# A change to a kernel

A Trainium2 kernel in raw Bass. Each change is traced through the code before it is run; then its result is given, and at the end why.

## The kernel

This version passes the check below. Parts that the changes do not touch are left out, as marked.

~~~python
import concourse.bass as bass
from concourse import mybir
from contextlib import ExitStack
F32 = mybir.dt.float32
F32R = mybir.dt.float32r
ALU = mybir.AluOpType
ACT = mybir.ActivationFunctionType
AX = mybir.AxisListType
P = 128
B, S, D = 8, 512, 128
TILES = S // P
NT = B * TILES
H, DH = 16, 64
PAIRS = H // 2
# ... lines 15 to 21 left out
E, HID = 8, 512
HT = HID // P
# ... lines 24 to 26 left out
AHEAD = 1
# ... lines 28 to 34 left out
def split_lo(nc, lo, src, hi):
    return nc.vector.tensor_tensor(lo, src, hi.bitcast(F32), ALU.subtract)
def product(nc, out, w, x, start=True, stop=True):
    (wh, wl), (xh, xl) = w, x
    nc.tensor.matmul(out, wl, xh, start=start, stop=False)
    nc.tensor.matmul(out, wh, xh, start=False, stop=False)
    return nc.tensor.matmul(out, wh, xl, start=False, stop=stop)
def prob_d2_kernel(nc, x, kern, wo0, w_r, w_k, w_v, mu_r, mu_k, wq1, wk1, wv1, wo1, gamma, beta,
# ... lines 43 to 45 left out
    with ctx:
# ... lines 47 to 54 left out
        ident = sb("ident", [P, P])
# ... lines 56 to 63 left out
        B1_T = sb("B1_T", [P, (E + 1) * HT])
# ... lines 65 to 75 left out
        MH = sb1("MH", [P, 2, PAIRS, P], F32R)
        ML = sb1("ML", [P, 2, PAIRS, P], F32R)
        WVH = sb1("WVH", [P, H * DH], F32R)
        WVL = sb1("WVL", [P, H * DH], F32R)
        WO = sb1("WO", [P, PAIRS, D])
        WR_T = sb1("WR_T", [P, 3, P])
        def batch(b):
            return XH[:, bass.ds(b * S, S)], XL[:, bass.ds(b * S, S)]
        PS = ctx.enter_context(nc.psum_tensor("PS", [P, 8, 512], F32))
        with ExitStack() as st:
            def tb(name, shape, dt=F32):
                return st.enter_context(nc.sbuf_tensor(name, shape, dt))
# ... lines 88 to 90 left out
            WQT = tb("WQT", [P, PAIRS, P])
            WKT = tb("WKT", [P, PAIRS, P])
# ... lines 93 to 97 left out
            RAWB1 = tb("RAWB1", [E * HT, P])
# ... lines 99 to 106 left out
            with nc.Block() as block:
# ... lines 108 to 114 left out
                def _(sp):
# ... lines 116 to 120 left out
                    wo_v = wo0[0].rearrange("(d j s) m -> s d j m", j=PAIRS, s=2)
                    for s in range(2):
                        load(WO[DH * s:DH * (s + 1), :, :], wo_v[s])
                    for k, w in enumerate((w_r, w_k, w_v, wv1, wo1)):
# ... lines 125 to 132 left out
                    for k, w in enumerate((gamma, beta)):
# ... lines 134 to 138 left out
                def _(pool):
                    link = Links(pool, g_links)
                    link(nc.gpsimd.memset(ident[:], 0.0))
                    link(nc.gpsimd.affine_select(out=ident[:], in_=ident[:], compare_op=ALU.not_equal, fill=1.0,
# ... lines 143 to 157 left out
                    nc.gpsimd.tensor_tensor(centre[:], ident[:], block_mean[:], ALU.subtract).then_inc(consts, 1)
                @block.tensor
                def _(pe):
                    pe.wait_ge(consts, 1)
                    pe.wait_ge(loaded, LOADS)
                    for k in range(3):
                        nc.tensor.transpose(PS[:, 0, k * P:(k + 1) * P], RAW[:, k, :], ident[:])
                    for k in range(2):
                        nc.tensor.transpose(PS[:, 1, k * P:(k + 1) * P], RAW[:, 3 + k, :], ident[:])
                    nc.tensor.transpose(PS[:, 1, 256:256 + E], RAWR[:], ident[0:E, 0:E])
                    nc.tensor.transpose(PS[:, 1, 288:288 + E * HT], RAWB1[:], ident[0:E * HT, 0:E * HT])
                    nc.tensor.transpose(PS[:, 1, 352:352 + E], RAWB2[:], ident[0:E, 0:E])
                    for f in range(2 * FT):
                        nc.tensor.matmul(PS[:, 2, f * P:(f + 1) * P], RAW1[:, f, :], centre[:], start=True, stop=True)
                    for w, bank in ((WQS, 3), (WKS, 5)):
                        for j in range(PAIRS):
                            last = nc.tensor.transpose(PS[:, bank + j // 4, (j % 4) * P:(j % 4 + 1) * P],
                                                       w[:, 2 * j:2 * j + 2, :].rearrange("p s d -> p (s d)"), ident[:])
                    last.then_inc(transposed, 1)
                    pe.wait_ge(copied, 2)
                    for s in range(2):
                        for j in range(PAIRS):
# ... lines 180 to 184 left out
                def _(dve):
# ... lines 186 to 194 left out
                    link(nc.vector.tensor_copy(WVH[:], WVS[:]))
                    split_lo(nc, WVL[:], WVS[:], WVH[:])
# ... lines 197 to 202 left out
                    nc.vector.memset(B1_T[:, E * HT:], 0.0)
                    nc.vector.memset(B2_T[:, E:], 0.0)
                    nc.vector.tensor_copy(B1_T[:, 0:E * HT], PS[:, 1, 288:288 + E * HT])
# ... lines 206 to 212 left out
                    m = PS[:, 0:4, :].rearrange("p a n -> p (a n)").rearrange("p (s j n) -> p s j n", s=2, j=PAIRS)
# ... lines 214 to 232 left out
        def layernorm_stage(tag, with_router):
            with ExitStack() as st:
                def tb(name, shape, dt=F32):
                    return st.enter_context(nc.sbuf_tensor(name + tag, shape, dt))
                def tsem(name):
                    return st.enter_context(nc.semaphore(name + tag))
# ... lines 239 to 243 left out
                normed, turned, stored, kept, logits, shifted, expd = map(
                    tsem, ("normed", "turned", "stored", "kept", "logits", "shifted", "expd"))
                with nc.Block() as block:
# ... lines 247 to 259 left out
                    def _(pe):
                        with pe.Fori(0, B // 2) as b0_half:
                            for p in range(2):
                                b = 2 * b0_half + p
                                pe.wait_ge(normed, b + 1)
                                for t in range(TILES):
                                    last = nc.tensor.transpose(PS[:, p, t * P:(t + 1) * P], XS[:, p, t, :], ident[:])
# ... lines 267 to 276 left out
                    def _(dve):
# ... lines 278 to 283 left out
                        with dve.Fori(0, B // 2) as b0_half:
                            for p in range(2):
                                b = 2 * b0_half + p
                                if with_router:
                                    dve.wait_ge(logits, b0_half * 2 + AHEAD)
# ... lines 289 to 291 left out
                                                                   MEAN[:, bass.ds(tok, 1)], RSTD[:, bass.ds(tok, 1)],
                                                                   ALU.subtract, ALU.mult)
                                last.then_inc(normed, 1)
                            for p in range(2):
                                b = 2 * b0_half + p
                                inner = Links(dve, v_links, before + b)
                                dve.wait_ge(kept, b + 1)
                                hi, lo = batch(b)
                                inner(nc.vector.tensor_copy(hi, XT[:, p, :]))
                                split_lo(nc, lo, XT[:, p, :], hi)
                        if with_router:
                            link.n = before + B
                            dve.wait_ge(logits, B + AHEAD)
                            lg = PS[:, 2, 0:NT * E].rearrange("p (t e) -> p t e", e=E)
                            wide = LX[:].unsqueeze(2).broadcast_to([P, NT, E])
                            link(nc.vector.tensor_reduce(LX[:], lg, AX.X, ALU.max))
                            nc.vector.tensor_tensor(LG[:], lg, wide, ALU.subtract).then_inc(shifted, 1)
                            dve.wait_ge(expd, 1)
                            link(nc.vector.tensor_reduce(LX[:], LG[:], AX.X, ALU.add))
                            link(nc.vector.reciprocal(LX[:], LX[:]))
                            for b in range(B):
                                nc.vector.tensor_tensor(SC[:, :, b * E:(b + 1) * E], LG[:, b * TILES:(b + 1) * TILES, :],
                                                        LX[:, b * TILES:(b + 1) * TILES].unsqueeze(2).broadcast_to([P, TILES, E]),
                                                        ALU.mult)
                    if with_router:
                        @block.sync
                        def _(sp):
                            sp.sem_inc(logits, AHEAD)
        layernorm_stage("1", False)
        with ExitStack() as st:
            def tb(name, shape, dt=F32):
                return st.enter_context(nc.sbuf_tensor(name, shape, dt))
            def tsem(name):
                return st.enter_context(nc.semaphore(name))
            GH = tb("GH", [P, 2, 2, S], F32R)
# ... lines 327 to 333 stand in the diff
            RSUM = tb("RSUM", [P, 2, 2])
            RINV = tb("RINV", [P, 2, 2])
            s_ready = tsem("s_ready")
            max_ready = tsem("max_ready")
            exp_ready = tsem("exp_ready")
            inv_ready = tsem("inv_ready")
            p_ready = tsem("p_ready")
            t_ready = tsem("t_ready")
            ta_copied = tsem("ta_copied")
            tb_copied = tsem("tb_copied")
            ga_ready = tsem("ga_ready")
# ... lines 345 to 352 stand in the diff
            o_copied = tsem("o_copied")
            wo_ready = tsem("wo_ready")
            added = tsem("added")
            zeros = tsem("zeros")
            gh_ready = tsem("gh_ready")
            norm_begun = tsem("norm_begun")
            with nc.Block() as block:
                @block.tensor
                def _(pe):
                    def scores(n, par, i, b):
                        if i == 0:
                            pe.wait_ge(ga_copied, n + 1)
                            pe.wait_ge(gb_copied, n + 1)
                        for s in range(2):
                            last = product(nc, PS[:, 2 * (i % 2) + s, :],
                                           (GH[:, par, s, i * P:(i + 1) * P], GL[:, par, s, i * P:(i + 1) * P]), batch(b))
                        last.then_inc(s_ready, 1)
                    def project_a(n, pair, b):
# ... lines 371 to 384 stand in the diff
                        pe.wait_ge(ta_copied, c + 1 + AHEAD)
                        pe.wait_ge(tb_copied, c + 1 + AHEAD)
                        for s in range(2):
                            for t in range(TILES):
                                last = nc.tensor.transpose(PS[:, 4 + s, t * P:(t + 1) * P], PR[:, par, s, t * P:(t + 1) * P],
                                                           ident[:])
                        last.then_inc(t_ready, 1)
                    def outputs(n, par, tiles):
                        if tiles[0] == 0:
                            pe.wait_ge(ta_copied, 4 * n + 5 + AHEAD)
                            pe.wait_ge(tb_copied, 4 * n + 5 + AHEAD)
                            pe.wait_ge(v_copied, n + 1 + AHEAD)
                        for t in tiles:
                            for s in range(2):
                                last = nc.tensor.matmul(PS[DH * s:DH * (s + 1), 7, :], V[:, par, t, DH * s:DH * (s + 1)],
                                                        PT[:, par, s, t, :], start=(t == 0), stop=(t == TILES - 1),
                                                        skip_group_check=True)
                        if tiles[-1] == TILES - 1:
                            last.then_inc(o_ready, 1)
                    def project_out(n, pair):
                        pe.wait_ge(o_copied, n + 2)
                        nc.tensor.matmul(PS[:, 6, :], WO[:, pair, :], OT[:], start=True, stop=True).then_inc(wo_ready, 1)
# ... lines 407 to 415 stand in the diff
                            par, nxt = h % 2, (h + 1) % PAIRS
# ... lines 417 to 428 stand in the diff
                            scores(n, par, 2, b)
# ... lines 430 to 438 stand in the diff
                    pe.wait_ge(v_copied, n + 1 + AHEAD)
                    outputs(n - 1, 1, range(TILES))
                    pe.wait_ge(added, n + AHEAD)
                    project_out(n - 1, PAIRS - 1)
                @block.vector
                def _(dve):
                    def row_max(c, par):
                        dve.wait_ge(s_ready, c + 1)
                        nc.vector.tensor_reduce(NMAX[:, par, :], PS[:, 2 * par:2 * par + 2, :], AX.X, ALU.max,
                                                negate=True).then_inc(max_ready, 1)
                    def invert(c, par):
                        dve.wait_ge(exp_ready, c + 1)
                        nc.vector.reciprocal(RINV[:, par, :], RSUM[:, par, :]).then_inc(inv_ready, 1)
                    def copy_turned(c, par, i):
                        dve.wait_ge(t_ready, c + 2)
                        nc.vector.tensor_copy(PT[:, par, 0, :, i * P:(i + 1) * P],
                                              PS[:, 4, :].rearrange("p (t q) -> p t q", q=P)).then_inc(ta_copied, 1)
# ... lines 456 to 464 stand in the diff
                    def accumulate(n, block_at, first):
                        dve.wait_ge(wo_ready, n + 2)
                        dve.wait_ge(added, n + 1 + AHEAD)
                        acc = ACCT[:, bass.ds(block_at * S, S)]
                        if first:
                            nc.vector.tensor_copy(acc, PS[:, 6, :]).then_inc(added, 1)
                        else:
                            nc.vector.tensor_tensor(acc, PS[:, 6, :], acc, ALU.add).then_inc(added, 1)
                    dve.sem_inc(ta_copied, AHEAD)
                    dve.sem_inc(added, AHEAD)
# ... lines 475 to 494 stand in the diff
                            copy_o(n - 1)
                            invert(4 * n + 2, 0)
                            copy_turned(4 * n + 1, par, 1)
                            row_max(4 * n + 3, 1)
                            accumulate(n - 1, b if h == 0 else b + 1, h == 1)
                            invert(4 * n + 3, 1)
                            copy_turned(4 * n + 2, par, 2)
                    n = B * PAIRS
                    copy_turned(4 * n - 1, 1, 3)
                    copy_o(n - 1)
                    accumulate(n - 1, B, False)
                @block.scalar
                def _(act):
                    def exps(c, par):
                        act.wait_ge(max_ready, c + 1)
                        for s in range(2):
                            last = nc.scalar.activation(PR[:, par, s, :], PS[:, 2 * par + s, :], ACT.Exp,
                                                        bias=NMAX[:, par, s:s + 1], accum_out=RSUM[:, par, s:s + 1])
                        last.then_inc(exp_ready, 1)
                    def copy_g(n, par, s):
                        act.wait_ge((ga_ready, gb_ready)[s], n + 1)
                        nc.scalar.activation(GH[:, par, s, :], PS[:, 6 + s, :], ACT.Copy).then_inc(gh_ready, 1)
                    def copy_turned(c, par, i):
                        act.wait_ge(t_ready, c + 2)
                        nc.scalar.activation(PT[:, par, 1, :, i * P:(i + 1) * P],
# ... lines 520 to 526 stand in the diff
                    copy_g(0, 0, 0)
                    copy_g(0, 0, 1)
                    copy_v(0, 0)
                    with act.Fori(0, B) as b:
                        for h in range(PAIRS):
                            n = b * PAIRS + h
                            par = h % 2
                            copy_g(n + 1, 1 - par, 0)
                            copy_g(n + 1, 1 - par, 1)
                            exps(4 * n, 0)
                            copy_turned(4 * n - 1, 1 - par, 3)
                            exps(4 * n + 1, 1)
# ... lines 539 to 546 stand in the diff
                def _(pool):
                    def normalise(c, par):
                        pool.wait_ge(inv_ready, c + 1)
                        pool.sem_inc(norm_begun, 1)
                        for s in range(2):
                            last = nc.gpsimd.tensor_scalar(PR[:, par, s, :], PR[:, par, s, :], RINV[:, par, s:s + 1], 1.0,
                                                           ALU.mult, ALU.mult)
                        last.then_inc(p_ready, 1)
                    pool.sem_inc(p_ready, AHEAD)
                    with pool.Fori(0, 2 * B * PAIRS) as c0_half:
                        c0 = 2 * c0_half
                        for p in range(2):
                            normalise(c0 + p, p)
        with ExitStack() as st:
            def tb(name, shape, dt=F32):
                return st.enter_context(nc.sbuf_tensor(name, shape, dt))
            def tsem(name):
                return st.enter_context(nc.semaphore(name))
            XP = tb("XP", [P, 2, S + 1])
            XD = tb("XD", [P, 2, S])
            XR = tb("XR", [P, 2, 2, S])
            R = tb("R", [P, 2, S])
            K = tb("K", [P, 2, S])
            Y = tb("Y", [P, 2, S])
            X1 = tb("X1", [P, 2, TILES, D])
            links, mixed, rk_ready, r_done, k_done, v_ready, y_done, y_turned, x1_done, x1_kept = map(
                tsem, ("links2", "mixed", "rk_ready", "r_done", "k_done", "v2_ready", "y_done", "y_turned", "x1_done", "x1_kept"))
            k_pos = tsem("k_pos")
            with nc.Block() as block:
                @block.vector
                def _(dve):
                    def mix(b, p, base):
                        link = Links(dve, links, base)
                        hi, lo = batch(b)
                        link(nc.vector.tensor_tensor(XP[:, p, 1:S + 1], hi.bitcast(F32), lo.bitcast(F32), ALU.add))
                        link(nc.vector.tensor_tensor(XD[:, p, :], XP[:, p, 1:S + 1], XP[:, p, 0:S], ALU.subtract))
# ... lines 583 to 587 left out
                    def finish(b, p):
                        link = Links(dve, links, 6 + 5 * b)
                        dve.wait_ge(v_ready, b + 1)
# ... lines 591 to 610 left out
                def _(pe):
# ... lines 612 to 617 left out
                    with pe.Fori(0, B // 2) as b0_half:
                        for p in range(2):
# ... lines 620 to 622 left out
                            nc.tensor.matmul(PS[:, 4 + p, :], WR_T[:, 2, :], K[:, p, :], start=True, stop=True).then_inc(v_ready, 1)
                            pe.wait_ge(y_done, b + 1)
                            for t in range(TILES):
                                last = nc.tensor.transpose(PS[:, 6 + p, t * P:(t + 1) * P], Y[:, p, t * P:(t + 1) * P], ident[:])
# ... lines 627 to 641 left out
        with ExitStack() as st:
            def tb(name, shape, dt=F32):
                return st.enter_context(nc.sbuf_tensor(name, shape, dt))
            def tsem(name):
                return st.enter_context(nc.semaphore(name))
# ... lines 647 to 661 left out
            turned, links, gated, stored, cleared = map(tsem, ("sc_turned", "links3", "gated", "gate_stored", "cleared"))
            with nc.Block() as block:
                @block.tensor
                def _(pe):
                    for t in range(TILES):
                        last = nc.tensor.transpose(PS[0:B * E, 0, t * P:(t + 1) * P], SC[:, t, :], ident[:])
# ... lines 668 to 685 left out
                def _(pool):
# ... lines 687 to 696 left out
                    for n, (base, sign) in enumerate(((-HD, 1), (2 * HD - 1, -1))):
# ... lines 698 to 709 left out
            XB = tb("XB", [P, 2, S], F32R)
# ... lines 711 to 714 left out
            QH = tb("QH", [P, FT, S], F32R)
            QL = tb("QL", [P, FT, S], F32R)
            KH = tb("KH", [P, FT, S], F32R)
            KL = tb("KL", [P, FT, S], F32R)
# ... lines 719 to 723 left out
            links, pj_ready, pj_copied, squared, summed, root_done, pj_normed, xb_ready = map(
                tsem, ("links4", "pj_ready", "pj_copied", "squared4", "summed4", "root_done", "pj_normed", "xb_ready"))
            qk_turned, q_ready, k_ready, kh_ready, kl_ready, v_ready, v_copied = map(
                tsem, ("qk_turned", "q_ready", "k_ready", "kh_ready", "kl_ready", "v_ready4", "v_copied4"))
            sc_ready, sq_done, masked, nd_ready, nd_copied, five_ready, five_read = map(
                tsem, ("sc_ready", "sq_done", "masked", "nd_ready", "nd_copied", "five_ready", "five_read"))
            mask_begun, square_begun = map(tsem, ("mask_begun", "square_begun"))
            FIVES = GROUPS + 2
            with nc.Block() as block:
                @block.tensor
                def _(pe):
                    def project(n, t, bank):
                        for k, (x, w) in enumerate(((1, WQKH), (0, WQKH), (0, WQKL))):
                            last = nc.tensor.matmul(PS[:, bank, :], XB[:, x, t * P:(t + 1) * P], w[:].rearrange("p f n -> p (f n)"),
                                                    start=(k == 0), stop=(k == 2))
                        last.then_inc(pj_ready, 1)
                    def turn(m, f, bank):
                        for t in range(TILES):
                            last = nc.tensor.transpose(PS[:, bank, t * P:(t + 1) * P], PJ[:, t, (FT * m + f) * P:(FT * m + f + 1) * P],
                                                       ident[:])
                        last.then_inc(qk_turned, 1)
                    def values():
                        for t in range(TILES):
                            for k, (x, w) in enumerate(((1, WV1H), (0, WV1H), (0, WV1L))):
                                last = nc.tensor.matmul(PS[:, 6, t * P:(t + 1) * P], XB[:, x, t * P:(t + 1) * P], w[:],
                                                        start=(k == 0), stop=(k == 2))
                        last.then_inc(v_ready, 1)
                    def scores(hh, h):
# ... lines 752 to 755 left out
                        for t in range(TILES):
                            pe.wait_ge(sq_done, TILES * hh + t + 1)
                            keys = slice(t * P, (t + 1) * P)
                            product(nc, PS[:, t, t * P:S], (KMH[:, slot, keys], KML[:, slot, keys]),
                                    (QH[:, f, t * P:S], QL[:, f, t * P:S])).then_inc(sc_ready, 1)
                    def outputs(g, r):
                        pe.wait_ge(masked, HPG * (g + 1) + AHEAD)
                        pe.wait_ge(nd_copied, g + 1 + AHEAD)
# ... lines 764 to 769 left out
                    def turn_outputs(g, r, use):
                        pe.wait_ge(nd_copied, g + 2 + AHEAD)
                        pe.wait_ge(five_read, use + AHEAD)
                        for t in range(TILES):
                            last = nc.tensor.transpose(PS[:, 5, t * P:(t + 1) * P], ND[:, r % 2, t * P:(t + 1) * P], ident[:])
                        last.then_inc(five_ready, 1)
                    def turn_back(use):
                        pe.wait_ge(five_read, use + AHEAD)
                        for t in range(TILES):
                            last = nc.tensor.transpose(PS[:, 5, t * P:(t + 1) * P], YN[:, t, :], ident[:])
                        last.then_inc(five_ready, 1)
                    def project_out(use):
                        pe.wait_ge(five_read, use + AHEAD)
                        nc.tensor.matmul(PS[:, 5, :], WVO_T[:, 1, :], YT, start=True, stop=True).then_inc(five_ready, 1)
                    pe.sem_inc(sc_ready, SC_AHEAD)
                    pe.wait_ge(xb_ready, 1)
# ... lines 786 to 792 left out
                    with pe.Fori(0, B) as b:
                        g, use = GROUPS * b, FIVES * b
                        for h in range(H1):
# ... lines 796 to 802 left out
                            elif h == 2:
                                pe.wait_ge(q_ready, 2 * b + 2)
                                values()
                            elif h == 3:
                                turn_outputs(g - 1, 3, use)
                            elif h == 4:
                                pe.wait_ge(xb_ready, b + 2)
# ... lines 810 to 812 left out
                            elif h == 5:
                                outputs(g, 0)
                                pe.wait_ge(v_copied, b + 1)
# ... lines 816 to 840 left out
                def _(act):
# ... lines 842 to 856 left out
                    act.sem_inc(nd_copied, AHEAD)
# ... lines 858 to 871 left out
                def _(dve):
                    def load_batch(b):
                        hi, lo = batch(b)
                        nc.vector.tensor_copy(XB[:, 0, :], hi.bitcast(F32))
                        nc.vector.tensor_copy(XB[:, 1, :], lo.bitcast(F32)).then_inc(xb_ready, 1)
# ... lines 877 to 887 left out
                    def take_turned(m, u, f, bank, link):
# ... lines 889 to 891 left out
                        elif not isinstance(u, int):
                            dve.wait_ge(k_ready, u)
                        link(nc.vector.tensor_scalar(QK[:], PS[:, bank, :], GB[:, 0:1], GB[:, 1:2], ALU.mult, ALU.add))
                        hi, lo = ((QH, QL), (KH, KL))[m]
                        link(nc.vector.tensor_copy(hi[:, f, :], QK[:]))
                        split_lo(nc, lo[:, f, :], QK[:], hi[:, f, :]).then_inc((q_ready, k_ready)[m], 1)
# ... lines 898 to 901 left out
                    def divide(r, use, link):
                        dve.wait_ge(five_ready, use + 1)
                        dve.wait_ge(five_read, use + AHEAD)
# ... lines 905 to 915 left out
                    load_batch(0)
                    dve.sem_inc(five_read, AHEAD)
# ... lines 918 to 928 left out
                    with dve.Fori(0, B) as b:
                        link = Links(dve, links, base + PER_B * b)
                        use = FIVES * b
                        for h in range(H1):
# ... lines 933 to 941 left out
                            elif h == 3:
                                dve.wait_ge(v_ready, b + 1)
                                nc.vector.tensor_copy(V1[:, :, :, 0:HD].rearrange("p t h d -> p (t h) d"),
                                                      PS[:, 6, :].rearrange("p (c d) -> p c d", d=HD)).then_inc(v_copied, 1)
                                load_batch(b + 1)
# ... lines 947 to 974 left out
                def _(pool):
                    def square_projection(n, t):
                        pool.wait_ge(pj_copied, n + 1)
                        if not isinstance(n, int) or n:
# ... lines 979 to 986 left out
                    pool.sem_inc(masked, AHEAD)
                    for t in range(TILES):
                        square_projection(t, t)
                    pool.wait_ge(k_ready, 1)
                    mask_low(0, 0)
                    mask_low(1, 1)
                    with pool.Fori(0, B) as b:
                        for h in range(H1):
                            if h == H1 - AWAY:
                                pool.wait_ge(k_ready, 2 * b + 3)
                            elif h == HPT - AWAY:
                                pool.wait_ge(k_ready, 2 * b + 2)
                            mask_low(H1 * b + h + AWAY, (h + AWAY) % H1)
                            if 5 <= h < 9:
                                square_projection(TILES * b + h - 1, h - 5)
                            pool.wait_ge(sq_done, TILES * (H1 * b + h + 1) + TILES)
                            slot = A[:, h % (2 * HPG), 0, 0:P]
                            diag = bass.AP(slot.tensor, slot.offset, [A[:].ap[0], [S + P, TILES], [1, P]])
                            nc.gpsimd.tensor_tensor(diag, diag, causal[:].unsqueeze(1).broadcast_to([P, TILES, P]),
                                                    ALU.mult).then_inc(masked, 1)
        with ExitStack() as st:
            def tb(name, shape, dt=F32):
                return st.enter_context(nc.sbuf_tensor(name, shape, dt))
            def tsem(name):
                return st.enter_context(nc.semaphore(name))
            W1 = tb("W1", [P, 2, HID])
            W2 = tb("W2", [P, 2, HID])
            W1H = tb("W1H", [P, 2, HID], F32R)
            W1L = tb("W1L", [P, 2, HID], F32R)
            W2H = tb("W2H", [P, 2, HID], F32R)
            W2L = tb("W2L", [P, 2, HID], F32R)
            BC = tb("BC", [P, 2, HT + 1])
            HB = tb("HB", [P, 2, HT, S])
            HH = tb("HH", [P, 2, HT, S], F32R)
            HL = tb("HL", [P, 2, HT, S], F32R)
            GT = tb("GT", [P, 2, S])
            TMP = tb("TMP", [P, 2, S])
            w_sem = [tsem(f"w_loaded{k}") for k in range(2)]
# ... lines 1025 to 1031 stand in the diff
                def _(sp):
                    def load_weights(e, k):
                        sp.dma_start(W1[:, k, :], w1[bass.ds(e, 1)].rearrange("a d n -> (a d) n")).then_inc(w_sem[k], 16)
                        sp.dma_start(W2[:, k, :].rearrange("p (j d) -> p j d", d=D),
                                     w2[bass.ds(e, 1)].rearrange("a (j p) d -> (a p) j d", p=P)).then_inc(w_sem[k], 16)
                    def gates_of(e):
                        with sp.Fori(0, B // 2) as b_half:
                            for p in range(2):
                                b = 2 * b_half + p
                                sp.wait_ge(scaled, e * B + b - 1 + TWO)
                                sp.dma_start(GT[:, p, :], gate_dram[bass.ds(b * E + e, 1), :].broadcast_to([P, S])).then_inc(g_sem[p], 16)
                    load_weights(0, 0)
                    load_weights(1, 1)
                    with sp.Fori(0, E // 2 - 1) as e_half:
                        for k in range(2):
                            sp.wait_ge(w_split, 2 * e_half + k + 1)
                            load_weights(2 * e_half + k + 2, k)
                            gates_of(2 * e_half + k)
                    gates_of(E - 2)
                    sp.wait_ge(w_split, E - 1)
                    sp.sem_inc(w_sem[0], 32)
                    gates_of(E - 1)
                @block.tensor
                def _(pe):
                    def hidden(n, k, b, j):
                        cols = slice(j * P, (j + 1) * P)
                        pe.wait_ge(gelu_done, HT * n + j + 1)
                        product(nc, PS[:, j, :], (W1H[:, k, cols], W1L[:, k, cols]), batch(b)).then_inc(h_ready, 1)
                    def output(n, k, p, j):
                        cols = slice(j * P, (j + 1) * P)
                        pe.wait_ge(low_done, HT * n + j + 1)
                        last = product(nc, PS[:, 4 + p, :], (W2H[:, k, cols], W2L[:, k, cols]),
                                       (HH[:, p, j, :], HL[:, p, j, :]), start=(j == 0), stop=(j == HT - 1))
                        if j == HT - 1:
                            last.then_inc(y_ready, 1)
                    def step(n, k, p, next_k, next_b):
                        hidden(n + 1, next_k, next_b, 0)
                        hidden(n + 1, next_k, next_b, 1)
                        pe.wait_ge(scaled, n - 1 + TWO)
                        output(n, k, p, 0)
                        hidden(n + 1, next_k, next_b, 2)
                        output(n, k, p, 1)
                        hidden(n + 1, next_k, next_b, 3)
                        output(n, k, p, 2)
                        output(n, k, p, 3)
                    pe.wait_ge(w_split, 1)
                    for j in range(HT):
                        hidden(0, 0, 0, j)
                    with pe.Fori(0, E // 2) as e_half:
                        for k in range(2):
                            e = 2 * e_half + k
                            with pe.Fori(0, B // 2 - 1) as b_half:
                                for p in range(2):
                                    b = 2 * b_half + p
                                    step(e * B + b, k, p, k, b + 1)
                            step(e * B + B - 2, k, 0, k, B - 1)
                            pe.wait_ge(w_split, e + 2)
                            step(e * B + B - 1, k, 1, 1 - k, 0)
                @block.scalar
                def _(act):
                    def high(n, p, j):
                        act.wait_ge(gelu_done, HT * n + j + 1 + HT)
                        nc.scalar.activation(HH[:, p, j, :], HB[:, p, j, :], ACT.Copy).then_inc(high_done, 1)
                    act.sem_inc(gelu_done, HT)
                    with act.Fori(0, E // 2) as e_half:
                        for k in range(2):
                            e = 2 * e_half + k
                            act.wait_ge(b_ready, e + 1)
                            act.sem_inc(e_begun, 1)
                            with act.Fori(0, B // 2) as b_half:
                                for p in range(2):
                                    n = e * B + 2 * b_half + p
                                    for j in range(HT):
# ... lines 1105 to 1113 stand in the diff
                        nc.vector.tensor_copy(BC[:, k, 0:HT], B1_T[:, bass.ds(e * HT, HT)])
                        nc.vector.tensor_copy(BC[:, k, HT:HT + 1], B2_T[:, bass.ds(e, 1)]).then_inc(b_ready, 1)
                        dve.wait_ge(w_sem[k], 16 * e + 32 - 16 * k)
                        nc.vector.tensor_copy(W1H[:, k, :], W1[:, k, :])
                        nc.vector.tensor_copy(W2H[:, k, :], W2[:, k, :]).then_inc(w_high, 1)
                        dve.wait_ge(w_high, e + 1)
                        split_lo(nc, W1L[:, k, :], W1[:, k, :], W1H[:, k, :])
                        split_lo(nc, W2L[:, k, :], W2[:, k, :], W2H[:, k, :]).then_inc(w_split, 1)
                    dve.sem_inc(scaled, TWO)
                    prepare(0, 0)
                    with dve.Fori(0, E // 2) as e_half:
                        for k in range(2):
                            e = 2 * e_half + k
                            dve.wait_ge(scaled, e * B + TWO)
                            prepare(e + 1, 1 - k)
                            with dve.Fori(0, B // 2) as b_half:
                                for p in range(2):
# ... lines 1131 to 1137 stand in the diff
                                    dve.wait_ge(added, n - 1 + TWO)
                                    nc.vector.scalar_tensor_tensor(TMP[:, p, :], PS[:, 4 + p, :], BC[:, k, HT:HT + 1], GT[:, p, :],
                                                                   ALU.add, ALU.mult).then_inc(scaled, 1)
                @block.gpsimd
                def _(pool):
                    pool.sem_inc(added, TWO)
                    with pool.Fori(0, E) as e:
                        with pool.Fori(0, B // 2) as b_half:
                            for p in range(2):
                                b = 2 * b_half + p
                                n = e * B + b
                                pool.wait_ge(added, n + TWO)
                                pool.wait_ge(scaled, n + 1 + TWO)
                                pool.sem_inc(add_begun, 1)
                                acc = ACCT[:, bass.ds((b + 1) * S, S)]
                                nc.gpsimd.tensor_tensor(acc, acc, TMP[:, p, :], ALU.add).then_inc(added, 1)
        with ExitStack() as st:
            def tb(name, shape, dt=F32):
                return st.enter_context(nc.sbuf_tensor(name, shape, dt))
            def tsem(name):
                return st.enter_context(nc.semaphore(name))
            YC = tb("YC", [P, 2, S])
            RES = tb("RES", [P, 2, TILES, D])
            copied, turned, summed = map(tsem, ("copied6", "turned6", "summed6"))
            out_sem = [tsem(f"stored6_{p}") for p in range(2)]
            with nc.Block() as block:
                @block.vector
                def _(dve):
                    with dve.Fori(0, B // 2) as b0_half:
                        b0 = 2 * b0_half
                        for p in range(2):
                            b = b0 + p
                            nc.vector.tensor_copy(YC[:, p, :], ACCT[:, bass.ds((b + 1) * S, S)]).then_inc(copied, 1)
                        for p in range(2):
                            b = b0 + p
# ... lines 1173 to 1177 left out
                def _(pe):
                    with pe.Fori(0, B // 2) as b0_half:
                        b0 = 2 * b0_half
                        for p in range(2):
                            b = b0 + p
                            pe.wait_ge(copied, b + 1)
                            for t in range(TILES):
                                last = nc.tensor.transpose(PS[:, p, t * P:(t + 1) * P], YC[:, p, t * P:(t + 1) * P], ident[:])
# ... lines 1186 to 1217 left out
~~~

## The check

Each version is built for the chip and then run in the instruction-level simulator with its race detector on. The run must end, and the outputs must be finite and agree with the reference within bounds. A version can fail by a data race, a semaphore race, a deadlock, NaN or inf, wrong values, a read of memory that it has not written, or a refusal by the build. The simulator fills memory that was never written with NaN and refuses most reads of bytes that still belong to an earlier tile.

## Change 1, to the kernel above

~~~diff
--- before.py
+++ after.py
@@ -327,7 +327,7 @@
             GL = tb("GL", [P, 2, 2, S], F32R)
             PR = tb("PR", [P, 2, 2, S])
             PT = tb("PT", [P, 2, 2, TILES, S])
-            VT = tb("VT", [P, S])
+            XB = tb("XB1", [P, 2, S], F32R)
             V = tb("V", [P, 2, TILES, P])
             OT = tb("OT", [P, S])
             NMAX = tb("NMAX", [P, 2, 2])
@@ -345,8 +345,7 @@
             gb_ready = tsem("gb_ready")
             ga_copied = tsem("ga_copied")
             gb_copied = tsem("gb_copied")
-            vt_ready = tsem("vt_ready")
-            vt_copied = tsem("vt_copied")
+            xb_ready = tsem("xb_ready1")
             v_ready = tsem("v_ready")
             v_copied = tsem("v_copied")
             o_ready = tsem("o_ready")
@@ -371,14 +370,13 @@
                         product(nc, PS[:, 6, :], (MH[:, 0, pair, :], ML[:, 0, pair, :]), batch(b)).then_inc(ga_ready, 1)
                     def project_b(n, pair, b):
                         product(nc, PS[:, 7, :], (MH[:, 1, pair, :], ML[:, 1, pair, :]), batch(b)).then_inc(gb_ready, 1)
-                    def values_t(n, pair, b):
+                    def values(n, pair):
                         pe.wait_ge(ga_copied, n + 1)
                         cols = slice(pair * P, (pair + 1) * P)
-                        product(nc, PS[:, 6, :], (WVH[:, cols], WVL[:, cols]), batch(b)).then_inc(vt_ready, 1)
-                    def values(n):
-                        pe.wait_ge(vt_copied, n + 1)
                         for t in range(TILES):
-                            last = nc.tensor.transpose(PS[:, 7, t * P:(t + 1) * P], VT[:, t * P:(t + 1) * P], ident[:])
+                            for k, (part, w) in enumerate(((1, WVH), (0, WVH), (0, WVL))):
+                                last = nc.tensor.matmul(PS[:, 6, t * P:(t + 1) * P], XB[:, part, t * P:(t + 1) * P], w[:, cols],
+                                                        start=(k == 0), stop=(k == 2))
                         last.then_inc(v_ready, 1)
                     def turn(c, par):
                         pe.wait_ge(p_ready, c + 1 + AHEAD)
@@ -407,9 +405,8 @@
                     pe.wait_ge(zeros, 1)
                     project_a(0, 0, 0)
                     project_b(0, 0, 0)
-                    values_t(0, 0, 0)
-                    pe.wait_ge(gb_copied, 1)
-                    values(0)
+                    pe.wait_ge(xb_ready, 1)
+                    values(0, 0)
                     with pe.Fori(0, B) as b:
                         for h in range(PAIRS):
                             n = b * PAIRS + h
@@ -417,12 +414,14 @@
                             nb = b + (h + 1) // PAIRS
                             scores(n, par, 0, b)
                             pe.wait_ge(added, n + AHEAD)
+                            pe.wait_ge(v_copied, n + 1 + AHEAD)
                             project_a(n + 1, nxt, nb)
-                            pe.wait_ge(v_copied, n + 1 + AHEAD)
                             project_b(n + 1, nxt, nb)
                             turn(4 * n - 1, 1)
                             scores(n, par, 1, b)
-                            values_t(n + 1, nxt, nb)
+                            if nxt == 0:
+                                pe.wait_ge(xb_ready, nb + 1)
+                            values(n + 1, nxt)
                             pe.wait_ge(gb_copied, n + 2)
                             outputs(n - 1, 1 - par, range(0, 2))
                             turn(4 * n, 0)
@@ -430,9 +429,8 @@
                             outputs(n - 1, 1 - par, range(2, TILES))
                             turn(4 * n + 1, 1)
                             scores(n, par, 3, b)
-                            pe.wait_ge(vt_copied, n + 2)
+                            pe.wait_ge(v_copied, n + 2 + AHEAD)
                             project_out(n - 1, (h - 1) % PAIRS)
-                            values(n + 1)
                             turn(4 * n + 2, 0)
                     n = B * PAIRS
                     turn(4 * n - 1, 1)
@@ -456,9 +454,10 @@
                     def split_g(n, par, s):
                         dve.wait_ge(gh_ready, 2 * n + s + 1)
                         split_lo(nc, GL[:, par, s, :], PS[:, 6 + s, :], GH[:, par, s, :]).then_inc((ga_copied, gb_copied)[s], 1)
-                    def copy_vt(n):
-                        dve.wait_ge(vt_ready, n + 1)
-                        nc.vector.tensor_copy(VT[:], PS[:, 6, :]).then_inc(vt_copied, 1)
+                    def load_batch(b):
+                        hi, lo = batch(b)
+                        nc.vector.tensor_copy(XB[:, 0, :], hi.bitcast(F32))
+                        nc.vector.tensor_copy(XB[:, 1, :], lo.bitcast(F32)).then_inc(xb_ready, 1)
                     def copy_o(n):
                         dve.wait_ge(o_ready, n + 2)
                         nc.vector.tensor_copy(OT[:], PS[:, 7, :]).then_inc(o_copied, 1)
@@ -475,20 +474,22 @@
                     nc.vector.memset(PR[:, 1, :, :], 0.0)
                     nc.vector.memset(PT[:, 1, :, :, :], 0.0)
                     nc.vector.memset(V[:, 1, :, :], 0.0).then_inc(zeros, 1)
+                    load_batch(0)
                     split_g(0, 0, 0)
                     split_g(0, 0, 1)
-                    copy_vt(0)
                     with dve.Fori(0, B) as b:
                         for h in range(PAIRS):
                             n = b * PAIRS + h
                             par = h % 2
                             row_max(4 * n, 0)
+                            if h == PAIRS - 1:
+                                dve.wait_ge(v_ready, n + 1)
+                                load_batch(b + 1)
                             split_g(n + 1, 1 - par, 0)
                             split_g(n + 1, 1 - par, 1)
                             copy_turned(4 * n - 1, 1 - par, 3)
                             invert(4 * n, 0)
                             row_max(4 * n + 1, 1)
-                            copy_vt(n + 1)
                             invert(4 * n + 1, 1)
                             copy_turned(4 * n, par, 0)
                             row_max(4 * n + 2, 0)
@@ -520,7 +521,9 @@
                                              PS[:, 5, :].rearrange("p (t q) -> p t q", q=P), ACT.Copy).then_inc(tb_copied, 1)
                     def copy_v(n, par):
                         act.wait_ge(v_ready, n + 1)
-                        nc.scalar.activation(V[:, par, :, :], PS[:, 7, :].rearrange("p (t q) -> p t q", q=P),
+                        if not isinstance(n, int):
+                            act.wait_ge(o_ready, n)
+                        nc.scalar.activation(V[:, par, :, :], PS[:, 6, :].rearrange("p (t q) -> p t q", q=P),
                                              ACT.Copy).then_inc(v_copied, 1)
                     act.sem_inc(tb_copied, AHEAD)
                     act.sem_inc(v_copied, AHEAD)
@@ -539,8 +542,8 @@
                             copy_turned(4 * n, par, 0)
                             exps(4 * n + 2, 0)
                             copy_turned(4 * n + 1, par, 1)
+                            copy_v(n + 1, 1 - par)
                             exps(4 * n + 3, 1)
-                            copy_v(n + 1, 1 - par)
                             copy_turned(4 * n + 2, par, 2)
                     copy_turned(4 * B * PAIRS - 1, 1, 3)
                 @block.gpsimd
@@ -1025,7 +1028,7 @@
             g_sem = [tsem(f"gates_loaded{k}") for k in range(2)]
             b_ready, h_ready, gelu_done, high_done, low_done, y_ready, scaled, added, w_split, links = map(
                 tsem, ("b_ready", "h_ready5", "gelu_done", "high_done", "low_done", "y_ready5", "scaled", "added5", "w_split", "links5"))
-            w_high, add_begun, e_begun = map(tsem, ("w_high", "add_begun", "e_begun"))
+            w_high, add_begun, e_begun, odd_done = map(tsem, ("w_high", "add_begun", "e_begun", "odd_done"))
             TWO = 2
             with nc.Block() as block:
                 @block.sync
@@ -1105,9 +1108,8 @@
                                         act.wait_ge(h_ready, HT * n + j + 1)
                                         nc.scalar.activation(HB[:, p, j, :], PS[:, j, :], ACT.Gelu,
                                                              bias=BC[:, k, j:j + 1]).then_inc(gelu_done, 1)
-                                        if j:
+                                        if j % 2:
                                             high(n, p, j - 1)
-                                    high(n, p, HT - 1)
                 @block.vector
                 def _(dve):
                     def prepare(e, k):
@@ -1131,7 +1133,12 @@
                                     b = 2 * b_half + p
                                     n = e * B + b
                                     for j in range(HT):
-                                        dve.wait_ge(high_done, HT * n + j + 1)
+                                        if j % 2:
+                                            dve.wait_ge(gelu_done, HT * n + j + 1 + HT)
+                                            nc.vector.tensor_copy(HH[:, p, j, :], HB[:, p, j, :]).then_inc(odd_done, 1)
+                                            dve.wait_ge(odd_done, HT // 2 * n + j // 2 + 1)
+                                        else:
+                                            dve.wait_ge(high_done, HT // 2 * n + j // 2 + 1)
                                         split_lo(nc, HL[:, p, j, :], HB[:, p, j, :], HH[:, p, j, :]).then_inc(low_done, 1)
                                     dve.wait_ge(y_ready, n + 1)
                                     dve.wait_ge(g_sem[p], 16 * e * (B // 2) + 16 * b_half + 16)
~~~

### Trace

1. Hunks in order.
 - `VT` [P,S] becomes `XB` ("XB1", [P,2,S], F32R).
 - `vt_ready`/`vt_copied` go, and `xb_ready` comes.
 - PE: `values_t` plus the transposes in bank 7 become twelve matmuls in bank 6, from `XB` and `WVH`/`WVL`.
 - PE prologue: the `gb_copied, 1` wait goes, and `xb_ready, 1` comes.
 - PE loop: the `v_copied` wait moves before `project_a`, `values` replaces `values_t`, and `v_copied, n + 2 + AHEAD` stands before `project_out`.
 - DVE: `copy_vt` goes, `load_batch` comes, with a reload at h=7.
 - ACT: `copy_v` reads bank 6, waits on `o_ready`, and moves before `exps(4n+3)`.
 - Expert stage: ACT keeps `high` for j=0,2; DVE copies j=1,3 under `odd_done`.

2. Operands of `values`. Stationary is `XB[:, part, t*P:(t+1)*P]` (D by 128 tokens), moving is `w[:, cols]` (D by 128 values), and the output is tokens by values in 128 columns of bank 6. The old path made values by tokens and transposed it, so `V` has the same layout. The terms are lo·WVH, hi·WVH and hi·WVL, the same three that `product` formed. Copies from `hi.bitcast(F32)` and `lo.bitcast(F32)` into F32R keep the parts.

3. Does `start=(k == 0)` at t=1 spoil t=0? The Trainium skill's PSUM page says a first matmul clears written-bits over the bank, not data. Group t=0 is finished by then and its columns are not written again, so its data stay.

4. Who writes `XB` before its first read? `load_batch(0)` raises `xb_ready` to 1, and PE waits for 1 before `values(0, 0)`. For b=0, h=7: n=7, nxt=0, nb=1, and PE waits for 2. DVE calls `load_batch(1)`, raising it to 2. At b=7, h=7 PE waits for 9 and the ninth load gives 9. That load takes batch(8), which `project_a` of the same trip also reads. The increment sits on the second copy; the skill calls the VectorE queue strict FIFO, with the next operation not starting before the pipe empties, so the first half has been written too.

5. Can the reload overwrite `XB` too early? `dve.wait_ge(v_ready, n + 1)` at n=7 needs 8, which `values(7)` gives in trip 6. It is the last user of batch 0, and matmuls complete in program order. `values(8)` needs `xb_ready` 2. Closed on both sides.

6. Bank 6 through trip n=0. `added` ≥ AHEAD holds from the start. `v_copied` ≥ 1+AHEAD means `copy_v(0)` has read the bank, then `project_a(1)` writes. `values(1, …)` waits `ga_copied` 2: ACT `copy_g(1)` precedes DVE `split_g(1)` through `gh_ready`, so both readers are finished. `copy_v(1)` gives `v_copied` 2+AHEAD, which PE awaits before `project_out(-1)`. `accumulate(-1)` gives `added` 1+AHEAD, which trip 1 awaits before `project_a(2)`. At n=20: waits 20+AHEAD, 21+AHEAD, 22, 22+AHEAD, by the same chain. After the loop n=64: `v_copied` 65+AHEAD and `added` 64+AHEAD precede `project_out(63)`; `accumulate(62)` is covered.

7. Bank 7 lost its value transposes and a wait. `project_b(n + 1)` must follow `copy_o(n-2)`. In trip n-1, `project_out(n-2)` waits `o_copied, n`; `copy_o(-1)` gives 1, so `copy_o(n-2)` gives n. `outputs(n - 1, …)` waits `gb_copied, n + 2`, so the split of bank 7 has finished. At the start PE writes nothing to bank 7 between `project_b(0)` and `scores(0)`, which waits `gb_copied` 1 before `project_b(1)`. The removed prologue wait leaves no hole.

8. `V` reuse. `copy_v(n+1, 1-par)` overwrites what `outputs(n-1, 1-par)` reads. ACT waits `o_ready, n+1`; `outputs(-1)` gives 1, so `outputs(n-1)` gives n+1. `copy_v(0, 0)` skips this, and slot 0 has no reader yet. `copy_v(1)` also falls after the slot 1 memset, because PE awaited `zeros`. `outputs(n)` checks `v_copied, n+1+AHEAD`.

9. Is there a cycle? ACT reaches `copy_v(n+1)` after `copy_turned(4n+1)`, which already needs `turn(4n+1)`; PE issues that after `outputs(n-1, 2..3)`. So `o_ready` is already on its way. PE then does `scores(3)` and waits for `v_copied`, and ACT's `copy_v` stands before `exps(4n+3)`, so it does not hang on the rest. DVE runs `copy_o(n-1)` on `o_ready` n+1, then `accumulate(n-1)` on `wo_ready`, which PE raises after that wait. At h=7 DVE's `v_ready` wait concerns the preceding trip's matmuls. `values` needs `split_g(n+1, 0)`, behind `copy_g(n+1)`, whose inputs PE produced earlier. No loop closes.

10. Expert stage, counts. For n=0 ACT does gelu0, gelu1, high0, gelu2, gelu3, high2; `high_done` goes to 2. DVE asks 1 at j=0 and 2 at j=2. Odd: j=1 asks `gelu_done` 6 (4 seeded plus 2), copies, and asks `odd_done` 1; j=3 asks 8 and 2. At n=63: `high_done` 127, 128 and `odd_done` 127, 128, matching 64·2. `gelu_done` at j=3 is 260, the last value produced.

11. Does DVE's new `HH` write race with PE's read of the same slot at n-2? `gelu(n,j)` follows `h_ready` from `hidden(n,j)`, which PE issues in step n-1 after all of `output(n-2)`. PE completes in order, so that read has ended. PE reads the new `HH` after `low_done`, raised by the `split_lo` that waited for `odd_done`. `HB` is overwritten at n+2 only after `hidden(n+2)`, behind `output(n, …)` and its `low_done`; the new copy precedes those splits on DVE.

12. Can the new ordering stall? DVE at j=2 needs high2, after gelu3, after `hidden(n,3)` in step n-1, which needs only `low_done` of n-1. The j=3 copy needs gelu3 alone. Nothing waits on later work.

13. Legality and space. ACT and VectorE read PSUM; the `HH` and `XB` copies stay in SBUF. Growth in the attention stage is 2 KiB per partition, small beside its roughly 66 KiB of listed tiles. Names `XB1`, `xb_ready1` and `odd_done` match no printed name; the omitted declarations cannot be checked.

14. Weighing. No fault was met. The riskiest new access is bank 6 shared by projection, values and output projection; `v_copied, n + 2 + AHEAD` and the moved `v_copied, n + 1 + AHEAD` close it. The `V` overwrite is closed by `act.wait_ge(o_ready, n)`. The forecast is a pass.

Verdict before the run: it passes the check (chance of passing: 88 in 100).

### Result

The version passed the check.

## Why change 1 passed

A near version failed with a data race:

~~~text
PsumBankConflict: PSUM bank conflict (core 0): Activation READ(PS) and the earlier PE WRITE(PS) both use PSUM bank 6, partitions 0-31, and nothing orders them: the earlier instruction is PE instruction #103 and engine Activation is only synchronized with PE instructions through #94.
Prior Instruction I-548 :  PE Matmult out=[dt.float32@PS_set+3072:[[4096, 128], [1, 512]]] in=[dt.float32r@XL_set:R[PE_tmp_539][[4608, 128], [1, 512]], dt.float32r@MH_set+128:[[2048, 128], [1, 128]]] start_tensor_calc=False stop_tensor_calc=True tile_size=(128, 128) tile_position=(0, 0)  update:S[ga_ready]++1
[cut]
~~~

From that version to this one:

~~~diff
--- before.py
+++ after.py
@@ -415,4 +415,5 @@
                             scores(n, par, 0, b)
                             pe.wait_ge(added, n + AHEAD)
+                            pe.wait_ge(v_copied, n + 1 + AHEAD)
                             project_a(n + 1, nxt, nb)
                             project_b(n + 1, nxt, nb)
~~~

The place where this could most easily have broken is PSUM bank 6. Values used to be read by `copy_v` from bank 7; now `values` leaves them in bank 6, and after the prologue's `values(0, 0)` the next writer there is `project_a(n + 1, nxt, nb)` of the first trip. The line that keeps it right is `pe.wait_ge(v_copied, n + 1 + AHEAD)`, moved to stand before `project_a`. For n=0 it asks for 1 + AHEAD, the seed plus the increment of `copy_v(0, 0)`.

The near version lacks exactly that line. Its message names an Activation read of `PS` in bank 6 against an earlier PE matmul that updates `ga_ready`, the last matmul of a `project_a`; the reader is likely `copy_v`. Activation was synchronized with PE only through #94, while the write is #103. In the first trip nine matmuls lie between: six of `scores(n, par, 0, b)` and three of `project_a`. So #94 fits the last matmul of `values(0, 0)`, which raises `v_ready`, and #103 the last of `project_a(1, …)`.

In later trips `pe.wait_ge(v_copied, n + 2 + AHEAD)` before `project_out` already covers the read, so the moved wait matters for the prologue's values. The rule comes from the message, and the PSUM skill page agrees: two engines on one bank and quadrant must be ordered.

On a chip. No chip run of this version is shown, and a pass in the simulator leaves that open.

The trace in hindsight. The forecast was right. Step 6 decided it: it runs trip 0 and puts `copy_v(0)` before `project_a(1)` through the moved wait. Step 9 is false in "ACT's `copy_v` stands before `exps(4n+3)`, so it does not hang on the rest" only if read as free of earlier work; the code puts it after `copy_turned(4n+1)`, which the same step states, so it stands. Recounted: `high_done` 2·64 = 128, `gelu_done` 4·63 + 3 + 1 + 4 = 260, `xb_ready` 9, all correct. Step 12 is false in "which needs only `low_done` of n-1": `hidden(n, 3)` also waits for `gelu_done`, and the step that issues it waits for `scaled`; both concern earlier work, so its conclusion stands. Step 4 leans on the pipe emptying between VectorE operations, but the VectorE skill page says that this is not a data-visibility fence and that an operation that is not held starts earlier, so that reason does not by itself show that the first copy has been written. The pass settles step 13's doubt over omitted names and space. Steps 4 and 13 leaned on unprinted lines, the extent of batch(8) and the omitted declarations.

To carry over. When a result moves to another PSUM bank, check that the bank's next writer waits for the new reader, and run the first loop trip separately, because a later wait inside the loop body may cover every trip except the prologue's.
